# A change to a kernel

A Trainium2 kernel in raw Bass. Each change is traced through the code before it is run; then its result is given, and at the end why.

## The kernel

This version passes the check below. Parts that the changes do not touch are left out, as marked.

~~~python
from contextlib import ExitStack
import concourse.bass as bass
from concourse import mybir
F32 = mybir.dt.float32
BF16 = mybir.dt.bfloat16
I32 = mybir.dt.int32
U32 = mybir.dt.uint32
ALU = mybir.AluOpType
ACT = mybir.ActivationFunctionType
AX_X = mybir.AxisListType.X
P = 128
LN_EPS = 1e-5
# ... lines 13 to 15 left out
TOPK_FLOOR = 1e-9
TOPK = 2
RSQRT_SEED = float(0x5F3759DF)
ROW = 132
ROW_PLACE = 128
def tower_kernel(nc, x, emb, pos, g1, b1, conv_w, conv_b, g2, b2, Wq, Wk, Wv, Wr, br, W1, fb1, W2, fb2, out):
    SEQS, L = x.shape
    ROWS_EMB, D = emb.shape
    TAPS = conv_w.shape[0]
    EXPERTS, _, HID = W1.shape
    assert L == P and D == P and HID == 2 * P
    T = SEQS * L
    GS = 4
    GROUPS = SEQS // GS
    N = GS * L
    PAD = TAPS - 1
# ... lines 32 to 34 left out
    FULL = TOPK * T // P
# ... lines 36 to 40 left out
    parts = nc.dram_tensor("parts", [TOPK * T, D], F32).ap()
    with ExitStack() as ctx:
        def sb(name, shape, dt=F32):
            return ctx.enter_context(nc.sbuf_tensor(name, shape, dt))
        def sem(name):
            return ctx.enter_context(nc.semaphore(name))
        bank = [ctx.enter_context(nc.psum_tensor(f"bank{i}", [P, 512], F32)) for i in range(8)]
        ids_i = sb("ids_i", [SEQS, L], I32)
        ids_f = sb("ids_f", [SEQS, 4, L])
        ids_b = sb("ids_b", [SEQS, L], BF16)
        emb_sb = sb("emb_sb", [ROWS_EMB, D])
        pos_sb = sb("pos_sb", [P, D])
        rows4 = sb("rows4", [4, P])
        cols4 = sb("cols4", [P, 4])
        convw_sb = sb("convw_sb", [P, TAPS, 2 * D])
        wqkv = sb("wqkv", [P, 3, D])
        wqkvT = sb("wqkvT", [P, 3, D])
# ... lines 58 to 64 stand in the diff
        fb2_bc = sb("fb2_bc", [P, EXPERTS, D])
        ident = sb("ident", [P, P])
        ident_b = sb("ident_b", [P, P], BF16)
        ones_b = sb("ones_b", [P, P], BF16)
# ... lines 69 to 75 left out
        onehot = sb("onehot", [ROWS_EMB, GROUPS, N])
        work_a = sb("work_a", [P, GROUPS, N])
        work_b = sb("work_b", [P, GROUPS, N])
        work_c = sb("work_c", [P, GROUPS, N])
        work_d = sb("work_d", [P, GROUPS, N])
        x1T = sb("x1T", [P, GROUPS, GS, PAD + L])
        h0 = sb("h0", [P, GROUPS, N])
        h1 = sb("h1", [P, GROUPS, N])
        spike_q = sb("spike_q", [P, GROUPS, N], BF16)
        spike_k = sb("spike_k", [P, GROUPS, N], BF16)
        spike_v = sb("spike_v", [P, GROUPS, N], BF16)
        routed = sb("routed", [P, GROUPS, N], BF16)
        stage = sb("stage", [P, TOPK, GROUPS, GS, ROW])
        LNS = 4
# ... lines 90 to 108 stand in the diff
        zeros_e = sb("zeros_e", [P, EXPERTS])
        tiles_upto = sb("tiles_upto", [P, EXPERTS])
        skip_rows = sb("skip_rows", [P, EXPERTS])
# ... lines 112 to 114 left out
        tile_w = sb("tile_w", [P, FULL], I32)
        tile_skip = sb("tile_skip", [P, FULL])
        tile_row_f = sb("tile_row_f", [P, FULL])
        tile_row = sb("tile_row", [P, FULL], I32)
        tail_row = sb("tail_row", [P, EXPERTS], I32)
# ... lines 120 to 124 left out
        y_sb = work_a[:].rearrange("p g (s d) -> p (g s) d", d=D)
        ids_in, emb_in, rows_in, conv_in, qkv_in = map(sem, ("ids_in", "emb_in", "rows_in", "conv_in", "qkv_in"))
        gb2_in, router_in, w1_in, w2_in, fb_in = map(sem, ("gb2_in", "router_in", "w1_in", "w2_in", "fb_in"))
        consts_ready = sem("consts_ready")
        pool_chain, dve_chain = sem("pool_chain"), sem("dve_chain")
# ... lines 130 to 145 stand in the diff
        xt_in = [sem(f"xt_in{i}") for i in range(U)]
        placed = [sem(f"placed{i}") for i in range(U)]
        t_xT_psum, t_xT, t_h_psum, t_h, t_act, t_actT_psum, t_actT, t_y_psum, t_y = map(
            sem, ("t_xT_psum", "t_xT", "t_h_psum", "t_h", "t_act", "t_actT_psum", "t_actT", "t_y_psum", "t_y"))
        parts_in = [sem(f"parts_in{g}") for g in range(GROUPS)]
        base_ready, y_out, stored = sem("base_ready"), sem("y_out"), sem("stored")
        def blocks(ap, s):
# ... lines 153 to 167 stand in the diff
            for step in range(TILES + max(TILE_STEPS.values())):
                for name, run in program.items():
                    if 0 <= step - TILE_STEPS[name] < TILES:
                        run(step - TILE_STEPS[name])
        def experts_of(eng):
            of = {}
            def load_expert(j):
                if j < FULL:
                    e = eng.value_load(tile_w[0:1, j:j + 1], min_val=0, max_val=EXPERTS - 1)
                    of[j] = bass.ds(e, 1)
                else:
                    of[j] = slice(j - FULL, j - FULL + 1)
# ... lines 180 to 187 stand in the diff
        block = ctx.enter_context(nc.Block())
        @block.sync
        def _(sp):
            sp.dma_start(ids_i[:], x).then_inc(ids_in, 16)
            sp.dma_start(emb_sb[:], emb).then_inc(emb_in, 16)
            sp.dma_start(pos_sb[:], pos).then_inc(emb_in, 16)
            for i, row in enumerate((g1, b1, conv_b[0:D], conv_b[D:2 * D])):
                sp.dma_start(rows4[i:i + 1, :], row.rearrange("(o n) -> o n", o=1)).then_inc(rows_in, 16)
            sp.dma_start(convw_sb[:], conv_w.rearrange("w i o -> i w o")).then_inc(conv_in, 16)
            for i, w in enumerate((Wq, Wk, Wv)):
                sp.dma_start(wqkv[:, i, :], w).then_inc(qkv_in, 16)
# ... lines 199 to 205 stand in the diff
                         fb1.rearrange("e h -> (e h)").partition_broadcast(P)).then_inc(fb_in, 16)
            sp.dma_start(fb2_bc[:].rearrange("p e d -> p (e d)"),
                         fb2.rearrange("e d -> (e d)").partition_broadcast(P)).then_inc(fb_in, 16)
            sp.wait_ge(consts_ready, 1)
            sp.dma_start(slots[DUMMY:DUMMY + P, :], zero_rows[:]).then_inc(dummy_out, 16)
            sp.wait_ge(count_ready, 1)
            for e in range(EXPERTS // 2):
                zero_fill(sp, e)
            sp.wait_ge(table_ready, 1)
            sp.wait_ge(dummy_out, 16)
            sp.wait_ge(rows_out, 16 * TOPK * SEQS)
            for j in range(TILES):
                u = j % U
                if j < FULL:
                    row = sp.value_load(tile_row[0:1, j:j + 1], min_val=0, max_val=DUMMY)
                else:
                    row = sp.value_load(tail_row[0:1, j - FULL:j - FULL + 1], min_val=0, max_val=DUMMY - P)
                if j == FULL:
                    sp.wait_ge(zeros_out, 16 * EXPERTS)
                if j >= U:
                    sp.wait_ge(placed[u], 16 * (j // U))
                sp.dma_start(xt[:, u, :], slots[bass.ds(row, P), :]).then_inc(xt_in[u], 16)
            for u in range(U):
                sp.wait_ge(placed[u], 16 * (TILES // U))
            both = parts.rearrange("(k b p) d -> k p b d", k=TOPK, p=P)
            for g in range(GROUPS):
                for k, buf in enumerate((work_a, work_b)):
                    sp.dma_start(by_seq(buf[:, g, :]), both[k, :, g * GS:(g + 1) * GS, :]).then_inc(parts_in[g], 16)
            tokens = out.rearrange("b t d -> t b d")
            for g in range(GROUPS):
                sp.wait_ge(y_out, g + 1)
                sp.dma_start(tokens[:, g * GS:(g + 1) * GS, :], by_seq(work_c[:, g, :])).then_inc(stored, 16)
            sp.wait_ge(stored, 16 * GROUPS)
        @block.gpsimd
        def _(pool):
            done = [0]
            def link(ins):
                done[0] += 1
                ins.then_inc(pool_chain, 1)
# ... lines 245 to 250 stand in the diff
            pool.memset(stage[:, :, :, :, D:], 0.0)
            pool.memset(chosen_sum[:, 0, :], 0.0)
            link(pool.memset(x1T[:], 0.0))
            link(pool.affine_select(out=ident[:], in_=ident[:], compare_op=ALU.not_equal, fill=1.0, base=0,
# ... lines 255 to 265 left out
                      allow_small_or_imprecise_dtypes=True)
            for k in range(TOPK):
                pool.iota(stage[:, k, :, :, ROW_PLACE:ROW_PLACE + 1].bitcast(I32), pattern=[[N, GROUPS], [P, GS], [0, 1]],
# ... lines 269 to 284 stand in the diff
            def scatter_rows(g):
                pool.wait_ge(staged, g + 1)
                pool.wait_ge(slots_ready, g + 1)
                for s in range(GS):
                    for k in range(TOPK):
                        pool.indirect_dma_start(
# ... lines 291 to 297 stand in the diff
                pool.wait_ge(t_y, j + 1)
                pool.indirect_dma_start(
                    out=parts, out_offset=bass.IndirectOffsetOnAxis(ap=xt[:, u, ROW_PLACE:ROW_PLACE + 1].bitcast(U32), axis=0),
# ... lines 301 to 303 left out
        def _(act):
            act.wait_ge(cols_psum, 1)
            act.activation(cols4[:, 0:2], bank[7][:, 0:2], ACT.Copy)
            act.activation(cols4[:, 2:4], bank[7][:, 2:4], ACT.Copy, scale=0.5).then_inc(cols_ready, 1)
            act.wait_ge(qkvT_psum, 1)
            act.activation(wqkvT[:].rearrange("p w n -> p (w n)"), bank[6][:, 0:3 * D], ACT.Copy).then_inc(qkvT_ready, 1)
            act.wait_ge(cols_ready, 1)
            def normalise(g, which, src, dst):
                act.wait_ge(ln_ready[which], g + 1)
                for s in range(GS):
                    last = act.activation(dst[s], src[s], ACT.Identity, scale=rs_work[:, which, g, 8, s:s + 1],
                                          bias=rs_work[:, which, g, 9, s:s + 1])
                last.then_inc(normed[which], 1)
# ... lines 317 to 323 stand in the diff
                               bias=cols4[:, 1:2]).then_inc(x1T_ready, 1)
            def gate(g):
                act.wait_ge(convg_psum, g + 1)
                act.activation(work["tanh"][:, g, :], bank[2][:], ACT.Tanh, scale=0.5,
                               bias=cols4[:, 3:4]).then_inc(tanh_ready, 1)
# ... lines 329 to 351 stand in the diff
            def evacuate_x(j):
                b = j % 2
                act.wait_ge(t_xT_psum, j + 1)
                act.activation(xtT[:, b, :], bank[b][:, 0:P], ACT.Copy).then_inc(t_xT, 1)
# ... lines 356 to 359 left out
            def evacuate_act(j):
                b = j % 2
                act.wait_ge(t_actT_psum, j + 1)
                act.activation(act_hT[:, b, :], bank[4 + b][:, 0:HID], ACT.Copy).then_inc(t_actT, 1)
            experts(evacuate_x=evacuate_x, evacuate_act=evacuate_act, gelu=gelu)
        @block.vector
        def _(dve):
            done = [0]
            def link(ins):
                done[0] += 1
                ins.then_inc(dve_chain, 1)
                dve.wait_ge(dve_chain, done[0])
            dve.wait_ge(ids_in, 16)
            link(dve.tensor_scalar(ids_f[:, 0, :], ids_i[:], 0.0, float(ROWS_EMB), ALU.is_lt, ALU.mult))
            link(dve.tensor_tensor(ids_f[:, 1, :], ids_f[:, 0, :], ids_i[:], ALU.add))
            dve.tensor_scalar(ids_b[:], ids_f[:, 1, :], 0.0, float(ROWS_EMB - 1), ALU.max,
                              ALU.min).then_inc(ids_ready, 1)
            dve.wait_ge(consts_ready, 1)
            for g in range(GROUPS):
# ... lines 379 to 429 stand in the diff
                dve.tensor_scalar(spike_k[:, g, :], bank[5][:], K_THRESH, None, ALU.is_ge)
                dve.tensor_scalar(spike_v[:, g, :], bank[6][:], V_THRESH, None, ALU.is_ge).then_inc(spikes_ready, 1)
            def route_mask(g):
                dve.wait_ge(score_psum, g + 1)
# ... lines 434 to 499 stand in the diff
            link(dve.tensor_scalar(tiles_i[:], count_i[:], P.bit_length() - 1, None, ALU.logical_shift_right))
            link(dve.tensor_copy(tiles_f[:], tiles_i[:]))
            dve.tensor_scalar(skip_rows[:], tiles_f[:], -float(P), float(REGION), ALU.mult, ALU.add)
            dve.scalar_tensor_tensor(out=tail_row[:], in0=tiles_f[:], scalar=float(P), in1=region_at[:], op0=ALU.mult,
                                     op1=ALU.add)
            link(dve.tensor_tensor_scan(tiles_upto[:], tiles_f[:], zeros_e[:], 0.0, ALU.add, ALU.add))
            every = [P, FULL, EXPERTS]
            link(dve.tensor_tensor(done_before[:], tile_id[:].unsqueeze(2).broadcast_to(every),
                                   tiles_upto[:].unsqueeze(1).broadcast_to(every), ALU.is_ge))
            dve.tensor_tensor(skipped[:], done_before[:], skip_rows[:].unsqueeze(1).broadcast_to(every), ALU.mult)
            link(dve.tensor_reduce(tile_expert[:], done_before[:], AX_X, ALU.add))
            link(dve.tensor_reduce(tile_skip[:], skipped[:], AX_X, ALU.add))
            dve.tensor_scalar(tile_w[:], tile_expert[:], float(EXPERTS - 1), None, ALU.min)
# ... lines 513 to 521 stand in the diff
            def add_b1(j):
                b = j % 2
                dve.wait_ge(t_h_psum, j + 1)
                dve.tensor_tensor(hid[:, b, :], bank[2 + b][:, 0:HID], flat(fb1_bc[:, expert_of(j), :]),
                                  ALU.add).then_inc(t_h, 1)
            def add_b2(j):
                u, b = j % U, j % 2
                dve.wait_ge(t_y_psum, j + 1)
                dve.tensor_tensor(y_sb[:, u, :], bank[6 + b][:, 0:D], flat(fb2_bc[:, expert_of(j), :]),
                                  ALU.add).then_inc(t_y, 1)
            experts(load_expert=load_expert, add_b2=add_b2, add_b1=add_b1)
            for g in range(GROUPS):
# ... lines 534 to 545 stand in the diff
        def _(pe):
            pe.wait_ge(consts_ready, 1)
            pe.wait_ge(ids_ready, 1)
            for g in range(GROUPS):
                for s in range(GS):
                    b = g * GS + s
                    last = pe.matmul(blocks(bank[2 + g][0:ROWS_EMB, :], s),
                                     ident_b[0:SEQS, b:b + 1].broadcast_to([SEQS, ROWS_EMB]), ids_b[:],
                                     start=True, stop=True)
                last.then_inc(ids_spread, 1)
            pe.wait_ge(rows_in, 64)
            pe.transpose(bank[7][:, 0:4], rows4[:], ident[0:4, 0:4]).then_inc(cols_psum, 1)
            pe.wait_ge(qkv_in, 48)
            pe.wait_ge(onehot_ready, GROUPS)
            for i in range(3):
                last = pe.transpose(bank[6][:, i * D:(i + 1) * D], wqkv[:, i, :], ident[:])
            last.then_inc(qkvT_psum, 1)
            def turn(dst, src):
                for s in range(GS):
                    last = pe.transpose(blocks(dst, s), src[s], ident[:])
                return last
            def parts_of(buf, g):
                return [blocks(buf[:, g, :], s) for s in range(GS)]
            def lookup(g):
                if g == 0:
                    pe.wait_ge(emb_in, 32)
# ... lines 572 to 579 stand in the diff
                turn(bank[0], parts_of(work["xhat"], g)).then_inc(xhatT_psum, 1)
            def conv(g):
                if g == 0:
                    pe.wait_ge(conv_in, 16)
                pe.wait_ge(x1T_ready, g + 1)
                for half, acc, free, full in ((1, bank[2], tanh_ready, convg_psum), (0, bank[3], a_ready, conva_psum)):
                    if g >= 1:
                        pe.wait_ge(free, g)
                    for w in range(TAPS):
# ... lines 589 to 599 stand in the diff
            def project(g):
                if g == 0:
# ... lines 602 to 608 stand in the diff
                pe.matmul(bank[5][:], wqkvT[:, 1, :], xaT, start=True, stop=True)
                for s in range(GS):
                    last = pe.matmul(blocks(bank[6], s), blocks(xaT, s), wqkvT[:, 2, :], start=True, stop=True)
                last.then_inc(qkv_psum, 1)
            def score(g):
                pe.wait_ge(spikes_ready, g + 1)
                for s in range(GS):
# ... lines 616 to 626 stand in the diff
                turn(bank[6], [stage[:, 0, g, s, 0:D] for s in range(GS)]).then_inc(xfT_psum, 1)
            def router(g):
                if g == 0:
                    pe.wait_ge(router_in, 32)
# ... lines 631 to 642 stand in the diff
                    behind = GS - 1 - s
                    pe.matmul(ranks[:, (s + 1) * EXPERTS:].rearrange("p (s e) -> p s e", e=EXPERTS), ones_b[:],
                              chosen_b[:, g, s * EXPERTS:(s + 1) * EXPERTS].unsqueeze(1)
                              .broadcast_to([P, behind, EXPERTS]), start=False, stop=False)
                pe.matmul(ranks.rearrange("p (s e) -> p s e", e=EXPERTS), ones_b[:],
                          chosen_sum[:, g, :].unsqueeze(1).broadcast_to([P, GS, EXPERTS]),
                          start=False, stop=True).then_inc(rank_psum, 1)
                if g == GROUPS - 1:
# ... lines 651 to 658 stand in the diff
            load_expert, expert_of = experts_of(pe)
            def turn_x(j):
                u, b = j % U, j % 2
                pe.wait_ge(xt_in[u], 16 * (j // U + 1))
                pe.transpose(bank[b][:, 0:P], xt[:, u, 0:D], ident[:]).then_inc(t_xT_psum, 1)
# ... lines 664 to 668 left out
            def turn_act(j):
                b = j % 2
                pe.wait_ge(t_act, j + 1)
                for c in range(2):
                    last = pe.transpose(bank[4 + b][:, c * P:(c + 1) * P], act_h[:, b, c * P:(c + 1) * P], ident[:])
                last.then_inc(t_actT_psum, 1)
            def second(j):
# ... lines 676 to 679 left out
                for c in range(2):
                    last = pe.matmul(bank[6 + b][:, 0:D], act_hT[:, b, c * P:(c + 1) * P],
                                     flat(w2_sb[:, expert_of(j), c, :]), start=(c == 0), stop=(c == 1))
                last.then_inc(t_y_psum, 1)
# ... lines 684 to 702 left out
~~~

## The check

Each version is built for the chip and then run in the instruction-level simulator with its race detector on. The run must end, and the outputs must be finite and agree with the reference within bounds. A version can fail by a data race, a semaphore race, a deadlock, NaN or inf, wrong values, a read of memory that it has not written, or a refusal by the build. The simulator fills memory that was never written with NaN and refuses most reads of bytes that still belong to an earlier tile.

## Change 1, to the kernel above

~~~diff
--- before.py
+++ after.py
@@ -58,7 +58,8 @@
         g2_bc = sb("g2_bc", [P, D])
         b2_bc = sb("b2_bc", [P, D])
         wr_sb = sb("wr_sb", [P, EXPERTS])
-        br_bc = sb("br_bc", [P, EXPERTS])
+        br_row = sb("br_row", [1, EXPERTS])
+        ones_row = sb("ones_row", [1, P])
         w1_sb = sb("w1_sb", [P, EXPERTS, HID])
         w2_sb = sb("w2_sb", [P, EXPERTS, 2, D])
         fb1_bc = sb("fb1_bc", [P, EXPERTS, HID])
@@ -90,19 +91,24 @@
         stats = sb("stats", [P, LNS, GROUPS, GS, 6])
         mean_var = sb("mean_var", [P, LNS, GROUPS, GS, 2])
         rs_work = sb("rs_work", [P, LNS, GROUPS, 10, GS])
-        probs = sb("probs", [P, GROUPS, 4, GS * EXPERTS])
-        row_stat = sb("row_stat", [P, GROUPS, 4, GS])
-        top8 = sb("top8", [P, GROUPS, GS, 8])
-        top8_at = sb("top8_at", [P, GROUPS, GS, 8], U32)
-        top_at = sb("top_at", [P, GROUPS, GS, TOPK])
+        logits = sb("logits", [P, GROUPS * GS, EXPERTS])
+        top8 = sb("top8", [P, GROUPS * GS, 8])
+        top8_at = sb("top8_at", [P, GROUPS * GS, 8], U32)
         chosen = sb("chosen", [P, GROUPS, TOPK, GS * EXPERTS])
         chosen_b = sb("chosen_b", [P, GROUPS, GS * EXPERTS], BF16)
+        group_sum = sb("group_sum", [P, GROUPS, EXPERTS])
         chosen_sum = sb("chosen_sum", [P, GROUPS + 1, EXPERTS], BF16)
-        rank_at = sb("rank_at", [P, GROUPS, 3, GS * EXPERTS])
+        rank_at = sb("rank_at", [P, GROUPS, GS * EXPERTS])
+        rank_of = sb("rank_of", [P, GROUPS, TOPK, GS * EXPERTS])
+        slot_f = sb("slot_f", [P, GROUPS, TOPK * GS])
         slot_of = sb("slot_of", [P, GROUPS, TOPK, GS], I32)
-        slot_f = sb("slot_f", [P, GROUPS, TOPK * GS])
-        w_work = sb("w_work", [P, GROUPS, 3, GS])
-        w_top = sb("w_top", [P, GROUPS, TOPK, GS])
+        shifted = sb("shifted", [P, GROUPS * GS, EXPERTS])
+        exps = sb("exps", [P, GROUPS * GS, EXPERTS])
+        top_shifted = sb("top_shifted", [P, GROUPS * GS, TOPK])
+        top_exps = sb("top_exps", [P, GROUPS * GS, TOPK])
+        top_probs = sb("top_probs", [P, GROUPS * GS, TOPK])
+        w_work = sb("w_work", [P, 5, GROUPS * GS])
+        w_top = sb("w_top", [P, GROUPS * GS, TOPK])
         count_i = sb("count_i", [P, EXPERTS], I32)
         tiles_i = sb("tiles_i", [P, EXPERTS], I32)
         tiles_f = sb("tiles_f", [P, EXPERTS])
@@ -130,16 +136,17 @@
         ids_ready, ids_spread, onehot_ready = map(sem, ("ids_ready", "ids_spread", "onehot_ready"))
         cols_psum, cols_ready, qkvT_psum, qkvT_ready = map(sem, ("cols_psum", "cols_ready", "qkvT_psum", "qkvT_ready"))
         x0_psum, x0_used = sem("x0_psum"), sem("x0_used")
+        stats_ready = [sem(f"stats{i}_ready") for i in range(LNS)]
         ln_ready = [sem(f"ln{i}_ready") for i in range(LNS)]
         normed = [sem(f"normed{i}") for i in range(LNS)]
         xhatT_psum, x1T_ready, convg_psum, conva_psum = map(sem, ("xhatT_psum", "x1T_ready", "convg_psum", "conva_psum"))
-        tanh_ready, a_ready, glu_ready, zT_ready, z_psum = map(sem, ("tanh_ready", "a_ready", "glu_ready", "zT_ready", "z_psum"))
-        scaled_ready, h0_ready = sem("scaled_ready"), sem("h0_ready")
+        tanh_ready, a_ready, glu_ready, z_psum, u_ready, h0_ready = map(
+            sem, ("tanh_ready", "a_ready", "glu_ready", "z_psum", "u_ready", "h0_ready"))
         xaT_psum, xaT_ready, qkv_psum, spikes_ready = map(sem, ("xaT_psum", "xaT_ready", "qkv_psum", "spikes_ready"))
         score_psum, routed_ready, attn_psum, h1_ready = map(sem, ("score_psum", "routed_ready", "attn_psum", "h1_ready"))
         xfT_psum, xfT_ready, logits_psum = map(sem, ("xfT_psum", "xfT_ready", "logits_psum"))
-        shifted_ready, exp_ready, chosen_ready, rank_psum, slots_ready = map(
-            sem, ("shifted_ready", "exp_ready", "chosen_ready", "rank_psum", "slots_ready"))
+        logits_ready, shifted_ready, exp_ready, chosen_ready, rank_psum, slots_ready = map(
+            sem, ("logits_ready", "shifted_ready", "exp_ready", "chosen_ready", "rank_psum", "slots_ready"))
         count_psum, count_ready, table_ready = map(sem, ("count_psum", "count_ready", "table_ready"))
         staged = sem("staged")
         rows_out, zeros_out, dummy_out = map(sem, ("rows_out", "zeros_out", "dummy_out"))
@@ -153,15 +160,33 @@
             return ap[:, s * P:(s + 1) * P]
         def by_seq(ap, n=P):
             return ap.rearrange("p (s n) -> p s n", n=n)
-        STAGES = ["x0", "ln0", "xhatT", "conv", "glu", "z", "ln1", "scale", "ln2", "xaT", "qkv",
-                  "score", "attn", "ln3", "xfT", "logits", "route", "rank"]
-        BEHIND = 4
-        def front(program):
-            for step in range(len(STAGES) + BEHIND * (GROUPS - 1)):
-                for g in range(GROUPS):
-                    at = step - BEHIND * g
-                    if 0 <= at < len(STAGES) and STAGES[at] in program:
-                        program[STAGES[at]](g)
+        STAGES = dict(x0=0, stats0=2, rsqrt0=3, ln0=6, xhatT=7, conv=9, glu=14, z=15, stats1=16, rsqrt1=17, h0=20,
+                      stats2=21, ln2=24, xaT=26, qkv=27, score=30, attn=31, stats3=32, ln3=34, xfT=36, logits=37,
+                      choose=38, rank=40, slot=41)
+        PERIOD = 16
+        def front(**program):
+            for _, g, stage in sorted((start + PERIOD * g, g, stage) for stage, start in STAGES.items()
+                                      for g in range(GROUPS)):
+                if stage in program:
+                    program[stage](g)
+        def rsqrt(eng, link, g, which):
+            var = mean_var[:, which, g, :, 1]
+            v, y, y2, h, q, z, a, b = (rs_work[:, which, g, i, :] for i in range(8))
+            link(eng.tensor_scalar(v, var, LN_EPS, None, ALU.add))
+            link(eng.tensor_scalar(y.bitcast(I32), v.bitcast(I32), -0.5, RSQRT_SEED, ALU.mult, ALU.add))
+            link(eng.tensor_tensor(y2, y, y, ALU.mult))
+            link(eng.tensor_tensor(h, y2, v, ALU.mult))
+            link(eng.scalar_tensor_tensor(out=q, in0=h, scalar=-10 / 3, in1=h, op0=ALU.add, op1=ALU.mult))
+            link(eng.scalar_tensor_tensor(out=z, in0=q, scalar=5.0, in1=y, op0=ALU.add, op1=ALU.mult))
+            link(eng.scalar_tensor_tensor(out=a, in0=z, scalar=-0.5 * 0.375 ** 3, in1=v, op0=ALU.mult, op1=ALU.mult))
+            link(eng.tensor_tensor(b, a, z, ALU.mult))
+            return eng.scalar_tensor_tensor(out=rstd(g, which), in0=b, scalar=1.5 * 0.375, in1=z, op0=ALU.add,
+                                            op1=ALU.mult)
+        def rstd(g, which):
+            return rs_work[:, which, g, 8, :]
+        def shift(eng, g, which):
+            return eng.scalar_tensor_tensor(out=rs_work[:, which, g, 9, :], in0=mean_var[:, which, g, :, 0], scalar=-1.0,
+                                            in1=rstd(g, which), op0=ALU.mult, op1=ALU.mult)
         TILE_STEPS = dict(load_expert=0, turn_x=0, evacuate_x=0, first=1, add_b1=1, gelu=2, turn_act=3,
                           evacuate_act=3, second=4, add_b2=4)
         def experts(**program):
@@ -180,8 +205,7 @@
             return load_expert, of.__getitem__
         def flat(ap):
             return ap.rearrange("p o n -> p (o n)")
-        work = dict(x0=work_a, xhat=work_b, tanh=work_c, a=work_d, glu=work_a, zT=work_b,
-                    zhat=work_c, scaled=work_d, xa=work_a, xaT=work_b, xfT=work_c)
+        work = dict(xhat=work_b, tanh=work_c, a=work_d, glu=work_a, u=work_c, xa=work_a, xaT=work_b, xfT=work_d)
         def zero_fill(eng, e):
             n = eng.value_load(count_i[0:1, e:e + 1], min_val=0, max_val=T)
             eng.dma_start(slots[bass.ds(n + e * REGION, P), :], zero_rows[:]).then_inc(zeros_out, 16)
@@ -199,7 +223,7 @@
             sp.dma_start(g2_bc[:], g2.partition_broadcast(P)).then_inc(gb2_in, 16)
             sp.dma_start(b2_bc[:], b2.partition_broadcast(P)).then_inc(gb2_in, 16)
             sp.dma_start(wr_sb[:], Wr).then_inc(router_in, 16)
-            sp.dma_start(br_bc[:], br.partition_broadcast(P)).then_inc(router_in, 16)
+            sp.dma_start(br_row[:], br.rearrange("(o n) -> o n", o=1)).then_inc(router_in, 16)
             sp.dma_start(w1_sb[:], W1.rearrange("e d h -> d e h")).then_inc(w1_in, 16)
             sp.dma_start(w2_sb[:], W2.rearrange("e (c p) d -> p e c d", p=P)).then_inc(w2_in, 16)
             sp.dma_start(fb1_bc[:].rearrange("p e h -> p (e h)"),
@@ -245,6 +269,7 @@
                 pool.wait_ge(pool_chain, done[0])
             pool.memset(ident[:], 0.0)
             pool.memset(ones_b[:], 1.0)
+            pool.memset(ones_row[:], 1.0)
             pool.memset(zero_rows[:], 0.0)
             pool.memset(zeros_e[:], 0.0)
             pool.memset(causal[:], 1.0)
@@ -269,16 +294,6 @@
                           base=k * T, channel_multiplier=1)
             pool.memset(zero_rows[:, ROW_PLACE:ROW_PLACE + 1].bitcast(I32), NOWHERE)
             pool.tensor_copy(ident_b[:], ident[:]).then_inc(consts_ready, 1)
-            def add_x1(g):
-                pool.wait_ge(glu_ready, g + 1)
-                pool.tensor_tensor(by_seq(work["zT"][:, g, :]), by_seq(work["glu"][:, g, :]),
-                                   x1T[:, g, :, PAD:], ALU.add).then_inc(zT_ready, 1)
-            def scale_g2(g):
-                if g == 0:
-                    pool.wait_ge(gb2_in, 32)
-                pool.wait_ge(normed[1], g + 1)
-                pool.tensor_tensor(by_seq(work["scaled"][:, g, :]), by_seq(work["zhat"][:, g, :]),
-                                   g2_bc[:].unsqueeze(1).broadcast_to([P, GS, D]), ALU.mult).then_inc(scaled_ready, 1)
             def copy_rows(g):
                 pool.wait_ge(normed[3], g + 1)
                 pool.tensor_copy(stage[:, 1, g, :, 0:D], stage[:, 0, g, :, 0:D]).then_inc(staged, 1)
@@ -291,7 +306,7 @@
                             out=slots, out_offset=bass.IndirectOffsetOnAxis(
                                 ap=slot_of[:, g, k, s:s + 1].bitcast(U32), axis=0),
                             in_=stage[:, k, g, s, :], in_offset=None).then_inc(rows_out, 16)
-            front(dict(glu=add_x1, scale=scale_g2, ln3=copy_rows, rank=scatter_rows))
+            front(ln3=copy_rows, slot=scatter_rows)
             last_place = pool.to_reg(TOPK * T - 1)
             for j in range(TILES):
                 u = j % U
@@ -317,7 +332,7 @@
             def parts_of(buf, g):
                 return [blocks(buf[:, g, :], s) for s in range(GS)]
             def norm_x0(g):
-                normalise(g, 0, parts_of(work["x0"], g), parts_of(work["xhat"], g))
+                normalise(g, 0, [blocks(bank[0], s) for s in range(GS)], parts_of(work["xhat"], g))
             def evacuate_x1T(g):
                 act.wait_ge(xhatT_psum, g + 1)
                 act.activation(x1T[:, g, :, PAD:], by_seq(bank[0][:]), ACT.Identity, scale=cols4[:, 0:1],
@@ -329,23 +344,22 @@
                 act.wait_ge(conva_psum, g + 1)
                 act.activation(work["a"][:, g, :], bank[3][:], ACT.Identity, scale=0.5,
                                bias=cols4[:, 2:3]).then_inc(a_ready, 1)
-            def norm_z(g):
-                normalise(g, 1, [blocks(bank[1], s) for s in range(GS)], parts_of(work["zhat"], g))
             def norm_h0(g):
                 normalise(g, 2, parts_of(h0, g), parts_of(work["xa"], g))
             def evacuate_xaT(g):
                 act.wait_ge(xaT_psum, g + 1)
                 act.activation(work["xaT"][:, g, :], bank[1][:], ACT.Copy).then_inc(xaT_ready, 1)
             def norm_h1(g):
-                normalise(g, 3, parts_of(h1, g), [stage[:, 0, g, s, 0:D] for s in range(GS)])
+                normalise(g, 3, [blocks(bank[4], s) for s in range(GS)], [stage[:, 0, g, s, 0:D] for s in range(GS)])
+                act.activation(h1[:, g, :], bank[4][:], ACT.Copy).then_inc(h1_ready, 1)
             def evacuate_xfT(g):
                 act.wait_ge(xfT_psum, g + 1)
                 act.activation(work["xfT"][:, g, :], bank[6][:], ACT.Copy).then_inc(xfT_ready, 1)
-            def exp_logits(g):
-                act.wait_ge(shifted_ready, g + 1)
-                act.activation(probs[:, g, 2, :], probs[:, g, 1, :], ACT.Exp).then_inc(exp_ready, 1)
-            front(dict(ln0=norm_x0, xhatT=evacuate_x1T, conv=gate, ln1=norm_z, ln2=norm_h0, xaT=evacuate_xaT,
-                       ln3=norm_h1, xfT=evacuate_xfT, route=exp_logits))
+            front(ln0=norm_x0, xhatT=evacuate_x1T, conv=gate, ln2=norm_h0, xaT=evacuate_xaT, ln3=norm_h1,
+                  xfT=evacuate_xfT)
+            act.wait_ge(shifted_ready, 1)
+            act.activation(exps[:], shifted[:], ACT.Exp)
+            act.activation(top_exps[:], top_shifted[:], ACT.Exp).then_inc(exp_ready, 1)
             act.wait_ge(count_ready, 1)
             for e in range(EXPERTS // 2, EXPERTS):
                 zero_fill(act, e)
@@ -379,51 +393,50 @@
                 dve.wait_ge(ids_spread, g + 1)
                 dve.tensor_scalar(onehot[:, g, :], bank[2 + g][0:ROWS_EMB, :], part_id[0:ROWS_EMB, :], None,
                                   ALU.is_equal).then_inc(onehot_ready, 1)
-            def rsqrt(g, which):
-                w = [rs_work[:, which, g, i, :] for i in range(10)]
-                var, mean = mean_var[:, which, g, :, 1], mean_var[:, which, g, :, 0]
-                v, y, y2, h, q, z, z2, c = w[:8]
-                link(dve.tensor_scalar(v, var, LN_EPS, None, ALU.add))
-                link(dve.tensor_scalar(y.bitcast(I32), v.bitcast(I32), -0.5, RSQRT_SEED, ALU.mult, ALU.add))
-                link(dve.tensor_tensor(y2, y, y, ALU.mult))
-                link(dve.tensor_tensor(h, y2, v, ALU.mult))
-                link(dve.scalar_tensor_tensor(out=q, in0=h, scalar=-10 / 3, in1=h, op0=ALU.add, op1=ALU.mult))
-                link(dve.scalar_tensor_tensor(out=z, in0=q, scalar=5.0, in1=y, op0=ALU.add, op1=ALU.mult))
-                link(dve.tensor_tensor(z2, z, z, ALU.mult))
-                link(dve.tensor_tensor(y2, z2, v, ALU.mult))
-                link(dve.tensor_scalar(c, y2, -0.5 * 0.375 ** 3, 1.5 * 0.375, ALU.mult, ALU.add))
-                link(dve.tensor_tensor(w[8], z, c, ALU.mult))
-                dve.scalar_tensor_tensor(out=w[9], in0=mean, scalar=-1.0, in1=w[8], op0=ALU.mult,
-                                         op1=ALU.mult).then_inc(ln_ready[which], 1)
             def layer_stats(g, which, src):
                 for s in range(GS):
                     last = dve.bn_stats(stats[:, which, g, s, :], blocks(src, s))
                 link(last)
                 for s in range(GS):
                     last = dve.bn_aggr(mean_var[:, which, g, s, :], stats[:, which, g, s, :])
-                link(last)
-                rsqrt(g, which)
-            def add_pos(g):
-                if g == 0:
-                    dve.wait_ge(emb_in, 32)
+                last.then_inc(stats_ready[which], 1)
+            def scale_and_shift(g, which):
+                dve.wait_ge(stats_ready[which], g + 1)
+                link(rsqrt(dve, link, g, which))
+                shift(dve, g, which).then_inc(ln_ready[which], 1)
+            def stats_x0(g):
                 dve.wait_ge(x0_psum, g + 1)
-                x0 = work["x0"][:, g, :]
-                link(dve.tensor_tensor(by_seq(x0), by_seq(bank[0][:]), pos_sb[:].unsqueeze(1).broadcast_to([P, GS, D]),
-                                       ALU.add))
-                layer_stats(g, 0, x0)
+                layer_stats(g, 0, bank[0])
+                scale_and_shift(g, 0)
             def glu(g):
                 dve.wait_ge(tanh_ready, g + 1)
                 dve.wait_ge(a_ready, g + 1)
                 dve.scalar_tensor_tensor(out=work["glu"][:, g, :], in0=work["tanh"][:, g, :], scalar=1.0,
                                          in1=work["a"][:, g, :], op0=ALU.add, op1=ALU.mult).then_inc(glu_ready, 1)
             def stats_z(g):
+                if g == 0:
+                    dve.wait_ge(gb2_in, 32)
                 dve.wait_ge(z_psum, g + 1)
                 layer_stats(g, 1, bank[1])
-            def add_b2(g):
-                dve.wait_ge(scaled_ready, g + 1)
-                link(dve.tensor_tensor(by_seq(h0[:, g, :]), by_seq(work["scaled"][:, g, :]),
-                                       b2_bc[:].unsqueeze(1).broadcast_to([P, GS, D]), ALU.add))
+                dve.wait_ge(stats_ready[1], g + 1)
+                for s in range(GS):
+                    last = dve.scalar_tensor_tensor(
+                        out=blocks(work["u"][:, g, :], s), in0=blocks(bank[1], s), scalar=mean_var[:, 1, g, s, 0:1],
+                        in1=g2_bc[:], op0=ALU.subtract, op1=ALU.mult)
+                last.then_inc(u_ready, 1)
+                rsqrt(dve, link, g, 1).then_inc(ln_ready[1], 1)
+            def make_h0(g):
+                dve.wait_ge(u_ready, g + 1)
+                dve.wait_ge(ln_ready[1], g + 1)
+                for s in range(GS):
+                    last = dve.scalar_tensor_tensor(
+                        out=blocks(h0[:, g, :], s), in0=blocks(work["u"][:, g, :], s), scalar=rstd(g, 1)[:, s:s + 1],
+                        in1=b2_bc[:], op0=ALU.mult, op1=ALU.add)
+                last.then_inc(h0_ready, 1)
+            def stats_h0(g):
+                dve.wait_ge(h0_ready, g + 1)
                 layer_stats(g, 2, h0[:, g, :])
+                scale_and_shift(g, 2)
             def spikes(g):
                 dve.wait_ge(qkv_psum, g + 1)
                 dve.tensor_scalar(spike_q[:, g, :], bank[4][:], Q_THRESH, None, ALU.is_ge)
@@ -434,66 +447,47 @@
                 dve.scalar_tensor_tensor(out=by_seq(routed[:, g, :]), in0=by_seq(bank[5][:]), scalar=MASK_THRESH,
                                          in1=causal[:].unsqueeze(1).broadcast_to([P, GS, P]), op0=ALU.is_gt,
                                          op1=ALU.mult).then_inc(routed_ready, 1)
-            def add_attn(g):
+            def stats_h1(g):
                 dve.wait_ge(attn_psum, g + 1)
-                link(dve.tensor_tensor(h1[:, g, :], bank[4][:], h0[:, g, :], ALU.add))
-                layer_stats(g, 3, h1[:, g, :])
+                layer_stats(g, 3, bank[4])
+                scale_and_shift(g, 3)
             def by_expert(ap):
                 return ap.rearrange("p (s e) -> p s e", e=EXPERTS)
-            def over_experts(ap):
-                return ap.unsqueeze(2).broadcast_to([P, GS, EXPERTS])
-            def shift_logits(g):
-                if g == 0:
-                    dve.wait_ge(router_in, 32)
+            def choose(g):
                 dve.wait_ge(logits_psum, g + 1)
-                logits, shifted = by_expert(probs[:, g, 0, :]), by_expert(probs[:, g, 1, :])
-                link(dve.tensor_tensor(logits, by_expert(bank[7][:, 0:GS * EXPERTS]),
-                                       br_bc[:].unsqueeze(1).broadcast_to([P, GS, EXPERTS]), ALU.add))
-                link(dve.tensor_reduce(row_stat[:, g, 0, :], logits, AX_X, ALU.max))
-                dve.tensor_tensor(shifted, logits, over_experts(row_stat[:, g, 0, :]),
-                                  ALU.subtract).then_inc(shifted_ready, 1)
-            def choose(g):
-                dve.wait_ge(exp_ready, g + 1)
-                e, p = by_expert(probs[:, g, 2, :]), by_expert(probs[:, g, 3, :])
-                link(dve.tensor_reduce(row_stat[:, g, 1, :], e, AX_X, ALU.add))
-                link(dve.reciprocal(row_stat[:, g, 2, :], row_stat[:, g, 1, :]))
-                link(dve.tensor_tensor(p, e, over_experts(row_stat[:, g, 2, :]), ALU.mult))
-                for s in range(GS):
-                    last = dve.max(top8[:, g, s, :], p[:, s, :])
+                seqs = slice(g * GS, (g + 1) * GS)
+                link(dve.tensor_copy(logits[:, seqs, :], by_expert(bank[7][:, 0:GS * EXPERTS])))
+                for s in range(g * GS, (g + 1) * GS):
+                    last = dve.max(top8[:, s, :], logits[:, s, :])
                 link(last)
-                for s in range(GS):
-                    last = dve.max_index(top8_at[:, g, s, :], top8[:, g, s, :], p[:, s, :])
+                for s in range(g * GS, (g + 1) * GS):
+                    last = dve.max_index(top8_at[:, s, :], top8[:, s, :], logits[:, s, :])
                 link(last)
-                link(dve.tensor_copy(top_at[:, g, :, :], top8_at[:, g, :, 0:TOPK]))
                 for k in range(TOPK):
                     last = dve.tensor_tensor(by_expert(chosen[:, g, k, :]),
                                              expert_id[:].unsqueeze(1).broadcast_to([P, GS, EXPERTS]),
-                                             over_experts(top_at[:, g, :, k]), ALU.is_equal)
+                                             top8_at[:, seqs, k].unsqueeze(2).broadcast_to([P, GS, EXPERTS]),
+                                             ALU.is_equal)
                 link(last)
                 dve.tensor_tensor(chosen_b[:, g, :], chosen[:, g, 0, :], chosen[:, g, 1, :],
                                   ALU.add).then_inc(chosen_ready, 1)
-                link(dve.tensor_tensor(w_work[:, g, 0, :], top8[:, g, :, 0], top8[:, g, :, 1], ALU.add))
-                link(dve.tensor_scalar(w_work[:, g, 1, :], w_work[:, g, 0, :], TOPK_FLOOR, None, ALU.max))
-                link(dve.reciprocal(w_work[:, g, 2, :], w_work[:, g, 1, :]))
-                for k in range(TOPK):
-                    dve.tensor_tensor(w_top[:, g, k, :], top8[:, g, :, k], w_work[:, g, 2, :], ALU.mult)
+                dve.wait_ge(chosen_ready, 2 * g + 1)
                 counts = chosen_b[:, g, :].rearrange("p (s e) -> p e s", e=EXPERTS)
-                link(dve.tensor_reduce(rank_at[:, g, 2, 0:EXPERTS], counts, AX_X, ALU.add))
-                dve.tensor_tensor(chosen_sum[:, g + 1, :], rank_at[:, g, 2, 0:EXPERTS], chosen_sum[:, g, :],
+                link(dve.tensor_reduce(group_sum[:, g, :], counts, AX_X, ALU.add))
+                dve.tensor_tensor(chosen_sum[:, g + 1, :], group_sum[:, g, :], chosen_sum[:, g, :],
                                   ALU.add).then_inc(chosen_ready, 1)
             def slots_of(g):
                 dve.wait_ge(rank_psum, g + 1)
-                at = by_expert(rank_at[:, g, 0, :])
-                link(dve.tensor_tensor(at, by_expert(bank[7][:, 64:64 + GS * EXPERTS]),
+                link(dve.tensor_tensor(by_expert(rank_at[:, g, :]), by_expert(bank[7][:, 64:64 + GS * EXPERTS]),
                                        region_at[:].unsqueeze(1).broadcast_to([P, GS, EXPERTS]), ALU.add))
-                link(dve.tensor_tensor(rank_at[:, g, 1:3, :], chosen[:, g, :, :],
-                                       rank_at[:, g, 0:1, :].broadcast_to([P, TOPK, GS * EXPERTS]), ALU.mult))
-                link(dve.tensor_reduce(slot_f[:, g, :], rank_at[:, g, 1:3, :].rearrange("p k (s e) -> p (k s) e", e=EXPERTS),
+                link(dve.tensor_tensor(rank_of[:, g, :, :], chosen[:, g, :, :],
+                                       rank_at[:, g, :].unsqueeze(1).broadcast_to([P, TOPK, GS * EXPERTS]), ALU.mult))
+                link(dve.tensor_reduce(slot_f[:, g, :], rank_of[:, g, :, :].rearrange("p k (s e) -> p (k s) e", e=EXPERTS),
                                        AX_X, ALU.add))
                 dve.tensor_copy(slot_of[:, g, :, :].rearrange("p k s -> p (k s)"),
                                 slot_f[:, g, :]).then_inc(slots_ready, 1)
-            front(dict(x0=add_pos, glu=glu, z=stats_z, scale=add_b2, qkv=spikes, score=route_mask, attn=add_attn,
-                       logits=shift_logits, route=choose, rank=slots_of))
+            front(stats0=stats_x0, glu=glu, stats1=stats_z, h0=make_h0, stats2=stats_h0, qkv=spikes, score=route_mask,
+                  stats3=stats_h1, choose=choose, slot=slots_of)
             dve.wait_ge(count_psum, 1)
             dve.tensor_copy(count_i[:], bank[7][:, 128:128 + EXPERTS]).then_inc(count_ready, 1)
             dve.wait_ge(count_ready, 1)
@@ -513,9 +507,24 @@
             link(dve.scalar_tensor_tensor(out=tile_row_f[:], in0=tile_id[:], scalar=float(P), in1=tile_skip[:],
                                           op0=ALU.mult, op1=ALU.add))
             dve.tensor_scalar(tile_row[:], tile_row_f[:], float(DUMMY), None, ALU.min).then_inc(table_ready, 1)
+            largest = top8[:, :, 0:1]
+            dve.tensor_tensor(shifted[:], logits[:], largest.broadcast_to([P, GROUPS * GS, EXPERTS]), ALU.subtract)
+            dve.tensor_tensor(top_shifted[:], top8[:, :, 0:TOPK], largest.broadcast_to([P, GROUPS * GS, TOPK]),
+                              ALU.subtract).then_inc(shifted_ready, 1)
+            dve.wait_ge(h1_ready, GROUPS)
             for g in range(GROUPS):
                 last = dve.tensor_tensor(by_seq(h0[:, g, :]), by_seq(h1[:, g, :]), stage[:, 0, g, :, 0:D], ALU.add)
             last.then_inc(base_ready, 1)
+            dve.wait_ge(exp_ready, 1)
+            link(dve.tensor_reduce(w_work[:, 0, :], exps[:], AX_X, ALU.add))
+            link(dve.reciprocal(w_work[:, 1, :], w_work[:, 0, :]))
+            link(dve.tensor_tensor(top_probs[:], top_exps[:],
+                                   w_work[:, 1, :].unsqueeze(2).broadcast_to([P, GROUPS * GS, TOPK]), ALU.mult))
+            link(dve.tensor_tensor(w_work[:, 2, :], top_probs[:, :, 0], top_probs[:, :, 1], ALU.add))
+            link(dve.tensor_scalar(w_work[:, 3, :], w_work[:, 2, :], TOPK_FLOOR, None, ALU.max))
+            link(dve.reciprocal(w_work[:, 4, :], w_work[:, 3, :]))
+            link(dve.tensor_tensor(w_top[:], top_probs[:],
+                                   w_work[:, 4, :].unsqueeze(2).broadcast_to([P, GROUPS * GS, TOPK]), ALU.mult))
             dve.wait_ge(table_ready, 1)
             dve.wait_ge(fb_in, 32)
             load_expert, expert_of = experts_of(dve)
@@ -534,12 +543,12 @@
                 dve.wait_ge(parts_in[g], 32)
                 for s in range(GS):
                     link_last = dve.scalar_tensor_tensor(
-                        out=blocks(work_d[:, g, :], s), in0=blocks(work_a[:, g, :], s), scalar=w_top[:, g, 0, s:s + 1],
+                        out=blocks(work_d[:, g, :], s), in0=blocks(work_a[:, g, :], s), scalar=w_top[:, g * GS + s, 0:1],
                         in1=blocks(h0[:, g, :], s), op0=ALU.mult, op1=ALU.add)
                 link(link_last)
                 for s in range(GS):
                     last = dve.scalar_tensor_tensor(
-                        out=blocks(work_c[:, g, :], s), in0=blocks(work_b[:, g, :], s), scalar=w_top[:, g, 1, s:s + 1],
+                        out=blocks(work_c[:, g, :], s), in0=blocks(work_b[:, g, :], s), scalar=w_top[:, g * GS + s, 1:2],
                         in1=blocks(work_d[:, g, :], s), op0=ALU.mult, op1=ALU.add)
                 last.then_inc(y_out, 1)
         @block.tensor
@@ -572,8 +581,11 @@
                 pe.wait_ge(onehot_ready, g + 1)
                 if g >= 1:
                     pe.wait_ge(x1T_ready, g)
-                for s in range(GS):
-                    last = pe.matmul(blocks(bank[0], s), blocks(onehot[:, g, :], s), emb_sb[:], start=True, stop=True)
+                pe.matmul(by_seq(bank[0][:]), ident[:], pos_sb[:].unsqueeze(1).broadcast_to([P, GS, D]),
+                          start=True, stop=False)
+                for s in range(GS):
+                    last = pe.matmul(blocks(bank[0], s), blocks(onehot[:, g, :], s), emb_sb[:], start=False,
+                                     stop=(s == GS - 1))
                 last.then_inc(x0_psum, 1)
             def turn_xhat(g):
                 pe.wait_ge(normed[0], g + 1)
@@ -589,11 +601,16 @@
                         last = pe.matmul(by_seq(acc[:]), convw_sb[:, w, half * D:(half + 1) * D],
                                          x1T[:, g, :, w:w + L], start=(w == 0), stop=(w == TAPS - 1))
                     last.then_inc(full, 1)
-            def turn_z(g):
-                pe.wait_ge(zT_ready, g + 1)
                 if g >= 1:
                     pe.wait_ge(xaT_ready, g)
-                turn(bank[1], parts_of(work["zT"], g)).then_inc(z_psum, 1)
+                for s in range(GS):
+                    pe.matmul(blocks(bank[1], s), x1T[:, g, s, PAD:], ident[:], start=(s == 0), stop=False)
+            def add_glu(g):
+                pe.wait_ge(glu_ready, g + 1)
+                for s in range(GS):
+                    last = pe.matmul(blocks(bank[1], s), blocks(work["glu"][:, g, :], s), ident[:], start=False,
+                                     stop=(s == GS - 1))
+                last.then_inc(z_psum, 1)
             def turn_xa(g):
                 pe.wait_ge(normed[2], g + 1)
                 turn(bank[1], parts_of(work["xa"], g)).then_inc(xaT_psum, 1)
@@ -602,7 +619,7 @@
                     pe.wait_ge(qkvT_ready, 1)
                 pe.wait_ge(xaT_ready, g + 1)
                 if g >= 1:
-                    pe.wait_ge(ln_ready[3], g)
+                    pe.wait_ge(h1_ready, g)
                     pe.wait_ge(xfT_ready, g)
                 xaT = work["xaT"][:, g, :]
                 pe.matmul(bank[4][:], wqkvT[:, 0, :], xaT, start=True, stop=True)
@@ -616,11 +633,12 @@
                     last = pe.matmul(blocks(bank[5], s), blocks(spike_k[:, g, :], s), blocks(spike_q[:, g, :], s),
                                      start=True, stop=True)
                 last.then_inc(score_psum, 1)
+                pe.matmul(bank[4][:], ident[:], h0[:, g, :], start=True, stop=False)
             def attend(g):
                 pe.wait_ge(routed_ready, g + 1)
                 for s in range(GS):
                     last = pe.matmul(blocks(bank[4], s), blocks(routed[:, g, :], s), blocks(spike_v[:, g, :], s),
-                                     start=True, stop=True)
+                                     start=False, stop=(s == GS - 1))
                 last.then_inc(attn_psum, 1)
             def turn_xf(g):
                 pe.wait_ge(normed[3], g + 1)
@@ -631,12 +649,14 @@
                 pe.wait_ge(xfT_ready, g + 1)
                 if g >= 1:
                     pe.wait_ge(slots_ready, g)
+                pe.matmul(bank[7][:, 0:GS * EXPERTS].rearrange("p (s e) -> p s e", e=EXPERTS), ones_row[:],
+                          br_row[:].unsqueeze(1).broadcast_to([1, GS, EXPERTS]), start=True, stop=False)
                 for s in range(GS):
                     last = pe.matmul(bank[7][:, s * EXPERTS:(s + 1) * EXPERTS], blocks(work["xfT"][:, g, :], s),
-                                     wr_sb[:], start=True, stop=True)
+                                     wr_sb[:], start=False, stop=(s == GS - 1))
                 last.then_inc(logits_psum, 1)
             def rank(g):
-                pe.wait_ge(chosen_ready, 2 * g + 2)
+                pe.wait_ge(chosen_ready, 2 * g + 1)
                 ranks = bank[7][:, 64:64 + GS * EXPERTS]
                 pe.matmul(ranks, before_b[:], chosen_b[:, g, :], start=True, stop=False)
                 for s in range(GS - 1):
@@ -651,8 +671,8 @@
                     pe.wait_ge(slots_ready, GROUPS)
                     pe.matmul(bank[7][:, 128:128 + EXPERTS], ones_b[:], chosen_sum[:, GROUPS, :],
                               start=True, stop=True).then_inc(count_psum, 1)
-            front(dict(x0=lookup, xhatT=turn_xhat, conv=conv, z=turn_z, xaT=turn_xa, qkv=project, score=score,
-                       attn=attend, xfT=turn_xf, logits=router, rank=rank))
+            front(x0=lookup, xhatT=turn_xhat, conv=conv, z=add_glu, xaT=turn_xa, qkv=project, score=score, attn=attend,
+                  xfT=turn_xf, logits=router, rank=rank)
             pe.wait_ge(table_ready, 1)
             pe.wait_ge(w1_in, 16)
             pe.wait_ge(w2_in, 16)
~~~

### Trace

1. Hunks in order.
- Buffers: `br_bc` becomes `br_row` [1, EXPERTS] and `ones_row` [1, P]; `probs`, `row_stat`, `top_at` go; `logits`, `group_sum`, `rank_of`, `shifted`, `exps` and the `top_*` tensors come; `w_work`, `w_top` and `top8` are reshaped.
- Semaphores: `stats_ready`, `u_ready`, `logits_ready` added; `zT_ready`, `scaled_ready` removed.
- Schedule: `STAGES` becomes a dict of start times, `PERIOD = 16`, `front` sorts by start + 16*g; `rsqrt`, `rstd`, `shift` move out.
- `work` map: `u` on work_c, `xfT` on work_d; `x0`, `zT`, `zhat`, `scaled` go.
- Sync: `br_row` DMA. Pool: `ones_row` memset; `add_x1`, `scale_g2` removed.
- ACT: `norm_x0` reads bank 0, `norm_h1` reads bank 4 and writes `h1`; the exps move after `front`.
- DVE: statistics from banks 0, 1, 4; `u`, `make_h0`, a new `choose`, late weights.
- PE: position add in bank 0; x1 into bank 1 inside `conv`; `add_glu`; h0 into bank 4; bias into bank 7; the `rank` wait drops to 2*g+1.

2. New operands. `ones_row` is written by Pool before `consts_ready`, on which PE waits at its start. `br_row` is DMA'd under `router_in`, and `router(0)` waits for 32, the total of the two DMAs. The K=1 matmul has lhsT [1, P] and rhs [1, GS, EXPERTS], giving [P, GS, EXPERTS], which matches bank 7's view. Each of the new PSUM-reading DVE instructions has one PSUM tensor input, within the one allowed by the Trainium skill's PSUM page. These are legal.

3. Accumulation in bank 0: `pe.matmul(by_seq(bank[0][:]), ident[:], pos_sb..., start=True, stop=False)` covers 512 columns and sets their bits; the four one-hot matmuls then have `start=False` and add. In bank 1, `start=(s == 0)` clears the whole bank's bits; s=1..3 find clear bits and overwrite, then `add_glu` adds. That matches the PSUM page of the Trainium skill on `first_mm`: it clears the bank and later groups' first writes overwrite. The values come out right provided no other matmul enters bank 1 between `conv(g)` and `add_glu(g)`.

4. Does `rank` wait for enough? It reads `chosen_b[:, g]`, increment 2g+1, and `chosen_sum[:, g]`, written by `choose(g-1)` as increment 2g. The value 2g+1 covers both. The count matmul reads `chosen_sum[:, GROUPS]` after `slots_ready` reaches GROUPS; that increment comes from DVE work after the write, on a FIFO queue, and `slots_of` itself waits on `dve_chain`. The lower wait is enough.

5. PE order under the new `front`. PE's stages are x0=0, xhatT=7, conv=9, z=15, xaT=26, qkv=27, score=30, attn=31, xfT=36, logits=37, rank=40. Group 0 has those times; group 1 has x0=16, xhatT=23, conv=25, z=31, xaT=42, qkv=43. Sorted: x0(0), xhatT(0), conv(0), z(0), x0(1), xhatT(1), conv(1) at 25, xaT(0) at 26, qkv(0) at 27, score(0) at 30, and so on. So `conv(1)` comes before `turn_xa(0)` in PE's instruction stream.

6. What does `conv(1)` wait for? The removed `def turn_z` leaves its guard behind as part of `conv`: after `last.then_inc(full, 1)` come `if g >= 1:` and `pe.wait_ge(xaT_ready, g)`, indented at the body of `conv`. For g=0 no wait. For g=1 it is `xaT_ready >= 1`.

7. Who raises `xaT_ready`? Only `evacuate_xaT`: `act.wait_ge(xaT_psum, g + 1)`, then the Copy with `.then_inc(xaT_ready, 1)`. For its first increment ACT needs `xaT_psum >= 1`. That comes only from `turn(bank[1], parts_of(work["xa"], g)).then_inc(xaT_psum, 1)` in `turn_xa(0)`, on PE. By step 5 this stands after `conv(1)`. PE waits for ACT, and ACT waits for a PE instruction behind the waiting one.

8. Can PE get round it? The wait sits on PE's own stream, so nothing after it is issued; the Tensor engine page of the Trainium skill lets only LDWEIGHTS be pulled ahead, not a matmul or transpose. No other printed line increments `xaT_psum` or `xaT_ready`. The earlier schedule did not have this: z had index 5, xaT 9, BEHIND 4, so z(1) and xaT(0) both fell on step 9 and the inner loop ran g=0 first.

9. Does PE reach the wait? `x0(1)` waits `x1T_ready >= 1`, given by ACT at time 7. `xhatT(1)` waits `normed[0] >= 2`; DVE's `stats0(1)` at 18 comes after `stats1(0)` at 16, which needs `z_psum` from z(0), already issued. ACT's `ln0(1)` is at 22, before ln2(0) at 24. `conv(1)` needs `x1T_ready >= 2`, ACT at 23. Its convolutions also need `tanh_ready` and `a_ready` at 1, from ACT's conv(0). All are supplied, so PE arrives at `xaT_ready >= 1` and stays.

10. Is GROUPS at least 2? `GROUPS = SEQS // GS` and the input shapes are not printed. The code's staggering, the `g >= 1` guards and per-group banks `bank[2 + g]` are written for several groups. With one group the cycle would not exist; this is the remaining doubt.

11. Remaining places. `project(g)` waits `h1_ready >= g`, raised after ACT's last read of bank 4 in `norm_h1(g-1)`, at time 34+16(g-1), before qkv(g) at 27+16g; this closes. `score` writes h0 into bank 4 after `spikes_ready`, so the DVE read of q is over, and h0 is ordered through normed[2] and xaT. The late weights wait on `exp_ready`, raised by ACT after `shifted_ready`, which DVE raises before that wait; there is no cycle there.

12. Weighing: no data fault was found ahead of the cycle in steps 5 to 8, and it holds on every schedule when there are two or more groups. The forecast is that PE stops in `conv(1)`, ACT in `evacuate_xaT(0)`, and the run ends as a deadlock.

Verdict before the run: it deadlocks (chance of passing: 5 in 100).

### Result

The version deadlocked.

~~~text
DeadlockException: Deadlock detected!
simulate(): machine quiescent with 46 timeline(s) still parked — deadlock:
  core 0 I-1213: parked on SemWait { wait: SyncWait { sync_type: semaphore, id: 144, ant_name: Some("xaT_psum"), wait_mode: sem_ge_imm, wait_value: Some(1), wait_reg: None }, receive_overhead_ns: 8 }
  core 0 I-1859: parked on SemWait { wait: SyncWait { sync_type: semaphore, id: 146, ant_name: Some("qkv_psum"), wait_mode: sem_ge_imm, wait_value: Some(1), wait_reg: None }, receive_overhead_ns: 7 }
[cut]
~~~

## Trying a fix

Steps 5 to 8 found it: ACT's `evacuate_xaT(0)` is the wait on `xaT_psum` for 1, and DVE's `spikes(0)` is `qkv_psum` for 1; the list is cut. The bank 1 guard and x1 matmuls must stand at z(g), behind xaT(g-1).

~~~diff
--- before.py
+++ after.py
@@ -602,9 +602,9 @@
                                          x1T[:, g, :, w:w + L], start=(w == 0), stop=(w == TAPS - 1))
                     last.then_inc(full, 1)
+            def add_glu(g):
                 if g >= 1:
                     pe.wait_ge(xaT_ready, g)
                 for s in range(GS):
                     pe.matmul(blocks(bank[1], s), x1T[:, g, s, PAD:], ident[:], start=(s == 0), stop=False)
-            def add_glu(g):
                 pe.wait_ge(glu_ready, g + 1)
                 for s in range(GS):
~~~

`turn_xa(0)` at 26 now precedes the wait in `add_glu(1)` at 31, and ACT reaches `evacuate_xaT(0)` after `gate(1)`, which `conv(1)` supplies. The same distance holds for later groups. Bank 1 then carries x1 and glu back to back, and `conv(g)` has already waited for x1T. No new buffer or semaphore is needed. The remaining risk is a race or a wrong value later in the large change, which the deadlock hid; none was found in the printed lines. Chance of passing: 88 in 100.

The patched version passed the check.

The run confirms that the deadlock is gone, and the check found no second fault behind it; it was not run on a chip. The patch cures the fault: guard, matmuls and bank 1 accumulation all stay. "must stand at z(g)" is too strong: any place after xaT(g-1) and before the glu matmuls would do. From group 1 on, the x1 matmuls now also follow `score(g-1)` and `attend(g-1)`.

## Why change 1 failed

The rule comes from the code: a queue cannot pass its own wait. Before the change, the guard on `xaT_ready` stood in `turn_z`, whose run for group g shared a step with `turn_xa(g-1)` and came second, because the inner loop takes the lower group first. By the rule cited in step 8, the transpose cannot be pulled ahead of the wait, so a chip would hang too (not run).

The trace in hindsight. The forecast was right. Steps 5 to 7 decided it: `conv(1)` at 9 + 16 = 25 precedes xaT(0) at 26, and the printed chain to `xaT_ready` passes through that later transpose. The recount in step 8 also holds. The proviso in step 3 was not followed up: in this order `turn_xa(0)` at 26 stands between `conv(1)` at 25 and `add_glu(1)` at 31 and writes bank 1, so dropping the guard alone would have lost x1 of group 1. The parked wait on `xaT_psum` confirms the ACT half of the cycle; the PE half rests on the code, and the pass of the patched version, which changes only where the guard and its matmuls stand on PE, bears it out. Step 10 could only infer several groups from the staggering and the guards, since the shapes are not printed. The deadlock settles that doubt: the cycle needs a second group, so GROUPS is at least 2.

To carry over. When work guarded by a wait is moved into an earlier stage of a software-pipelined queue, compute where that stage of the next group falls against the stage of the previous group that starts the awaited chain on the same queue.
